# A change to a kernel

A Trainium2 kernel in Tile for eight cores. Each change is traced through the code before it is run; then its result is given, and at the end why.

## The inputs

From the reference program:

~~~python
kernel_name = 'mk_recurrent_d1_jaxref_r4_57ef6a'
~~~

The reference program's inputs, by name, type and shape, before any split over the cores:

~~~text
L0_attn_x: bfloat16 [4, 1024, 256]
L0_attn_Wq: bfloat16 [256, 1024]
L0_attn_bq: bfloat16 [1024]
L0_attn_Wkv: bfloat16 [256, 256]
L0_attn_bkv: bfloat16 [256]
L0_attn_Wo: bfloat16 [1024, 256]
L0_ffn_router_w: bfloat16 [256, 8]
L0_ffn_router_b: bfloat16 [8]
L0_ffn_w1: bfloat16 [8, 256, 1024]
L0_ffn_b1: bfloat16 [8, 1024]
L0_ffn_w2: bfloat16 [8, 1024, 256]
L0_ffn_b2: bfloat16 [8, 256]
~~~

## The kernel

This version passes the check below. Parts that the changes do not touch are left out, as marked.

~~~python
import math
import ml_dtypes
import numpy as np
import concourse.bass as bass
import concourse.tile as tile
from concourse import libnrt, mybir
dt = mybir.dt
AF = mybir.ActivationFunctionType
ALU = mybir.AluOpType
AX = mybir.AxisListType
BF, F16, F32, I32, U32 = dt.bfloat16, dt.float16, dt.float32, dt.int32, dt.uint32
T, D, H, HD, E, FF = 1024, 256, 8, 128, 8, 1024
NB = T // 128
CAP = 512
SCALE = 1.0 / math.sqrt(HD)
NEG = -1.0e30
ROW = D // 2 + 3
def input_shard_spec():
    return {"L0_attn_x": (("core_a", "core_b"), None, None)}
def _tables():
    pos = np.arange(T, dtype=np.float32)[:, None]
    inv = np.exp(-math.log(10000.0) * np.arange(0, HD, 2, dtype=np.float32) / HD).astype(np.float32)
# ... lines 23 to 37 left out
def kernel(tc, ins, outs):
# ... lines 39 to 42 left out
    half = pid % 2
# ... lines 44 to 48 left out
    with (
        tc.sbuf_pool(name="const", bufs=1) as cp,
        tc.sbuf_pool(name="work", bufs=2) as wp,
        tc.tile_pool(name="dr", bufs=1, space=bass.MemoryType.DRAM) as dp,
        tc.psum_pool(name="ps_v", bufs=3) as ps_v,
        tc.psum_pool(name="ps_t", bufs=1) as ps_t,
    ):
        V = nc.vector
        ps_s_cm = tc.psum_pool(name="ps_s", bufs=2)
        ps_s = ps_s_cm.__enter__()
        xk = cp.tile([128, NB, D], BF, name="xk", tag="ba")
# ... lines 60 to 64 left out
        vec = cp.tile([128, 128], BF, name="vec")
        V.memset(vec[:], 0.0)
        wact = cp.tile([128, 1], F32, name="wact")
        V.memset(wact[:], 0.0)
        nc.scalar.activation(wact[:], wact[:], AF.Sqrt)
        eps = cp.tile([128, 1], F32, name="eps")
        V.memset(eps[:], 1e-5)
        wkv = cp.tile([128, 2, 256], BF, name="wkv")
        nc.sync.dma_start(out=wkv[:], in_=ins["L0_attn_Wkv"][:, :].rearrange("(k p) n -> p k n", p=128))
        wq = cp.tile([128, 2, 1024], BF, name="wq", tag="bb")
        nc.sync.dma_start(out=wq[:], in_=ins["L0_attn_Wq"][:, :].rearrange("(k p) n -> p k n", p=128))
        nc.scalar.dma_start(out=vec[0:8, :], in_=ins["L0_attn_bq"][:].rearrange("(a b) -> a b", b=128))
        nc.scalar.dma_start(out=vec[8:10, :], in_=ins["L0_attn_bkv"][:].rearrange("(a b) -> a b", b=128))
        nc.scalar.dma_start(out=vec[10:74, :], in_=ins["L0_ffn_b1"][:, :].rearrange("e (a b) -> (e a) b", b=128))
        nc.scalar.dma_start(out=vec[74:90, :], in_=ins["L0_ffn_b2"][:, :].rearrange("e (a b) -> (e a) b", b=128))
        peq = cp.tile([128, 512], F16, name="peq")
        nc.sync.dma_start(out=peq[:], in_=pe_q_d[bass.ds(half, 1)].rearrange("s p n -> (s p) n"))
        pek = cp.tile([128, T], F16, name="pek", tag="pk")
        nc.sync.dma_start(out=pek[:], in_=pe_k_d[:, :])
        maskb = cp.tile([128, 192], BF, name="maskb")
        nc.sync.dma_start(out=maskb[:], in_=mask_d[bass.ds(half, 1)].rearrange("s p n -> (s p) n"))
        bvb = cp.tile([128, HD], BF, name="bvb")
        nc.sync.dma_start(out=bvb[:], in_=ins["L0_attn_bkv"][HD:2 * HD].partition_broadcast(128))
        wo = cp.tile([128, H, D], BF, name="wo")
        w1 = cp.tile([128, E, 2, FF], BF, name="w1")
        w2 = cp.tile([128, E, 8, D], BF, name="w2")
        xo = cp.tile([128, 4, D], BF, name="xo")
        nc.sync.dma_start(out=xo[:], in_=x[0].rearrange("(t p s) d -> s p t d", p=128, s=2)[bass.ds(half, 1)].rearrange("s p t d -> (s p) t d"))
        rw = cp.tile([128, 2, E], BF, name="rw")
        nc.sync.dma_start(out=rw[:], in_=ins["L0_ffn_router_w"][:, :].rearrange("(k p) e -> p k e", p=128))
        rb = cp.tile([128, E], BF, name="rb")
        nc.sync.dma_start(out=rb[:], in_=ins["L0_ffn_router_b"][:].partition_broadcast(128))
        def load_experts(es):
            for e in es:
                nc.sync.dma_start(out=w1[:, e], in_=ins["L0_ffn_w1"][e].rearrange("(k p) n -> p k n", p=128))
                nc.sync.dma_start(out=w2[:, e], in_=ins["L0_ffn_w2"][e].rearrange("(c p) n -> p c n", p=128))
        load_experts(range(4))
        nc.sync.dma_start(out=wo[:], in_=ins["L0_attn_Wo"][:, :].rearrange("(h p) n -> p h n", p=128))
        warm = cp.tile([128, 512], BF, name="warm")
        V.memset(warm[:], 0.0)
        wps0 = ps_t.tile([128, 512], F32, name="wps0", tag="pt")
        for i in range(14):
            nc.tensor.matmul(wps0[:], lhsT=warm[:, 0:128], rhs=warm[:], start=True, stop=True)
        mhalf = cp.tile([128, 12], F32, name="mhalf")
        nc.gpsimd.memset(mhalf[:], -0.5)
        id16 = cp.tile([128, 128], F16, name="id16")
        nc.gpsimd.memset(id16[:], 1.0)
        nc.gpsimd.affine_select(out=id16[:], in_=id16[:], pattern=[[-1, 128]], compare_op=ALU.is_equal, fill=0.0, base=0, channel_multiplier=1)
        idb = cp.tile([128, 128], BF, name="idb")
        nc.gpsimd.tensor_copy(out=idb[:], in_=id16[:])
        ones = cp.tile([128, 128], BF, name="ones")
        nc.gpsimd.memset(ones[:], 1.0)
        mv = cp.tile([128, 12, 2], F32, name="mv")
        rstd = cp.tile([128, 12], F32, name="rstd")
        nmr = cp.tile([128, 12], F32, name="nmr")
        xn = cp.tile([128, NB, D], F16, name="xn", tag="bc")
        xnof = cp.tile([128, 4, ROW], F32, name="xnof")
        xno = xnof[:, :, 0:D // 2].bitcast(BF)
        iot = cp.tile([128, 512], F16, name="iot")
        nc.gpsimd.iota(iot[:], pattern=[[1, 512]], base=0, channel_multiplier=0, allow_small_or_imprecise_dtypes=True)
        slot = cp.tile([128, NB], F32, name="slot")
        nc.gpsimd.iota(slot[:], pattern=[[128, NB]], base=0, channel_multiplier=1, allow_small_or_imprecise_dtypes=True)
        nc.gpsimd.iota(xnof[:, :, D // 2 + 2], pattern=[[128, 4]], base=0, channel_multiplier=1, allow_small_or_imprecise_dtypes=True)
        tri = cp.tile([128, 128], BF, name="tri")
        nc.gpsimd.affine_select(out=tri[:], in_=ones[:], pattern=[[1, 128]], compare_op=ALU.is_gt, fill=0.0, base=0, channel_multiplier=-1)
        io8 = cp.tile([128, E], F32, name="io8")
        nc.gpsimd.iota(io8[:], pattern=[[1, E]], base=0, channel_multiplier=0, allow_small_or_imprecise_dtypes=True)
        sc = [cp.tile([128, 16], F32, name=f"sc{i}") for i in range(4)]
        for i in range(4):
            nc.gpsimd.memset(sc[i][:], 0.0)
        xnT = cp.tile([128, 2, T], F16, name="xnT", tag="bd")
        kT = cp.tile([128, T], F16, name="kT")
        v = cp.tile([128, NB, HD + 1], BF, name="v")
        nc.gpsimd.memset(v[:, :, HD:HD + 1], 1.0)
        vt = cp.tile([128, 128], F32, name="vt")
        q16 = cp.tile([128, NB, H, 64], F16, name="q16")
        h64 = half * 64
        def ln_stats(src, base, js):
            ln_aggr(ln_moments(src, base, js))
        def ln_moments(src, base, js):
            sts = []
            for j in js:
                st = wp.tile([128, 6], F32, name="st", bufs=4)
                V.bn_stats(out=st[:], in_=src[:, j, :])
                sts.append((base + j, st))
            return sts
        def ln_aggr(sts):
            for j, st in sts:
                V.bn_aggr(out=mv[:, j, :], in_=st[:])
        def ln_rstd(base):
            ve = wp.tile([128, 4], F32, name="ve")
            V.tensor_scalar(out=ve[:], in0=mv[:, base:base + 4, 1], scalar1=1e-5, scalar2=None, op0=ALU.add)
            nc.gpsimd.tensor_tensor(out=rstd[:, base:base + 4], in0=ve[:], in1=mhalf[:, base:base + 4], op=ALU.pow)
        def ln_apply(src, dst, base, eng=V, js=range(4)):
            for j in js:
                eng.tensor_scalar(out=dst[:, j, :], in0=src[:, j, :], scalar1=mv[:, base + j, 0:1], scalar2=rstd[:, base + j:base + j + 1], op0=ALU.subtract, op1=ALU.mult)
        def ln_first():
            nc.scalar.activation(rstd[:, 4:8], mv[:, 4:8, 1], AF.Sqrt, bias=eps[:, 0:1])
            V.reciprocal(out=rstd[:, 4:8], in_=rstd[:, 4:8])
            V.scalar_tensor_tensor(out=nmr[:, 7:8], in0=mv[:, 7:8, 0], scalar=-1.0, in1=rstd[:, 7:8], op0=ALU.mult, op1=ALU.mult)
            nc.scalar.activation(xn[:, 7, :], xk[:, 7, :], AF.Identity, scale=rstd[:, 7:8], bias=nmr[:, 7:8])
            ln_apply(xk[:, 4:8, :], xn[:, 4:8, :], 4, V, range(3))
        def xn_transpose(g):
            if g:
                tps = [ps_s.tile([128, 2, 1024], F16, name="tp", tag="sp")[:, 0, 0:512].rearrange("p (k n) -> p k n", k=2) for _ in range(2)]
            else:
                both = ps_v.tile([128, 2, 512], F16, name="tp", tag="pv")
                tps = [both[:, :, 256 * i:256 * i + 256] for i in range(2)]
            for j in range(4):
                for k in range(2):
                    nc.tensor.transpose(tps[j // 2][:, k, 128 * (j % 2):128 * (j % 2) + 128], xn[:, 4 * g + j, 128 * k:128 * k + 128], id16[:])
            if g:
                nc.scalar.copy(xnT[:, :, 512:768], tps[0])
                V.tensor_copy(out=xnT[:, :, 768:1024], in_=tps[1])
            else:
                return both
        kps, vpss, qps = {}, {}, {}
        def kproj(g):
            kp = kps[g] = ps_v.tile([128, 512], F32, name="kp", tag="pv")
            for k in range(2):
                nc.tensor.matmul(kp[:], lhsT=wkv[:, k, 0:128], rhs=xnT[:, k, 512 * g:512 * g + 512], start=(k == 0), stop=(k == 1))
        def kbias(g):
            V.scalar_tensor_tensor(out=kT[:, 512 * g:512 * g + 512], in0=kps[g][:], scalar=vt[:, 8:9], in1=pek[:, 512 * g:512 * g + 512], op0=ALU.add, op1=ALU.add)
        def qproj(g, h2, pool, tag, acts, heads=(0, 1)):
            qp = pool.tile([128, 2, 512 if tag == "sp" else 256], F32, name="qp", tag=tag)
            for a in heads:
                hd = 2 * h2 + a
                act = hd in acts
                qv = qp[:, a, 0:256].rearrange("p (m c) -> p m c", c=64)
                for k in range(2):
                    nc.tensor.matmul(qv, lhsT=wq[:, k, 128 * hd:128 * hd + 128], rhs=xnT[:, k, 512 * g:512 * g + 512].rearrange("p (m c) -> p m c", c=128)[:, :, bass.ds(h64, 64)], start=(k == 0), stop=(k == 1 and not (act and g)))
                if act and g:
                    nc.tensor.matmul(qp[:, a, 0:256], lhsT=id16[:], rhs=peq[:, 256 * g:256 * g + 256], start=False, stop=True)
                qps[g, hd] = qp, act
        def qbias(g, h2, aa=(0, 1)):
            for a in aa:
                hd = 2 * h2 + a
                qp, act = qps[g, hd]
                qv = qp[:, a, 0:256].rearrange("p (m c) -> p m c", c=64)
                if act:
                    nc.scalar.activation(q16[:, 4 * g:4 * g + 4, hd, :], qv, AF.Identity, bias=vt[:, hd:hd + 1])
                else:
                    V.scalar_tensor_tensor(out=q16[:, 4 * g:4 * g + 4, hd, :], in0=qv, scalar=vt[:, hd:hd + 1], in1=peq[:, 256 * g:256 * g + 256].rearrange("p (m c) -> p m c", c=64), op0=ALU.add, op1=ALU.add)
        def q_positions(m0, m1):
            qv = q16[:, m0:m1, 0:4, :]
            V.tensor_tensor(out=qv, in0=qv, in1=peq[:, 64 * m0:64 * m1].rearrange("p (m c) -> p m c", c=64).unsqueeze(2).to_broadcast([128, m1 - m0, 4, 64]), op=ALU.add)
        def vproj(g):
            vp = vpss[g] = ps_v.tile([128, 4, 128], F32, name="vp", tag="pv")
            for j in range(4):
                for k in range(2):
                    nc.tensor.matmul(vp[:, j, :], lhsT=xnT[:, k, 512 * g + 128 * j:512 * g + 128 * j + 128], rhs=wkv[:, k, 128:256], start=(k == 0), stop=(k == 1))
        def vbias(g):
            V.tensor_tensor(out=v[:, 4 * g:4 * g + 4, 0:HD], in0=vpss[g][:], in1=bvb[:].unsqueeze(1).to_broadcast([128, 4, HD]), op=ALU.add)
        maskT = cp.tile([128, H, 64], BF, name="maskT")
        yTe = [cp.tile([128, 2, CAP], BF, name=f"yTe{i}") for i in range(2)]
        xsT = cp.tile([128, 2, T + CAP], BF, name="xsT")
        yT = cp.tile([128, 2, T + CAP], BF, name="yT")
        xdr = dp.tile([T, ROW], F32, name="xdr")
        pT0 = cp.tile([128, 1, 512], BF, name="pT0")
        aT = cp.tile([128, H, NB, 64], BF, name="aT")
        s_sb = cp.tile([128, 4, D], BF, name="s_sb")
        rcall = cp.tile([128, NB, 4], F32, name="rcall")
        negc = cp.tile([128, 1], F32, name="negc")
        steps = []
        for m in range(NB - 1, 0, -1):
            js = [7, 4, 5, 6, 0, 1, 2, 3] if m == 7 else [m] + list(range(m))
            for i in range(0, m + 1, 2):
                steps.append((m, js[i:i + 2]))
        sidx = {m: [i for i, st_ in enumerate(steps) if st_[0] == m] for m in range(1, NB)}
        place = {(m, j): 2 * (i - sidx[m][0]) + a for i, (m, js) in enumerate(steps) for a, j in enumerate(js)}
        place[0, 0] = 0
        pts, pvs, ans, atps = {}, {}, {}, {}
        def shift():
            cps_ = ps_t.tile([128, 128], F32, name="csc", tag="pt")
            nc.tensor.matmul(cps_[:], lhsT=kT[:, 768:896], rhs=q16[:, 7, 0:2, :].rearrange("p a c -> p (a c)"), start=True, stop=True)
            cm = cp.tile([128, 1], BF, name="cm")
            V.tensor_reduce(out=cm[:], in_=cps_[:], op=ALU.max, axis=AX.X)
            return cm
        def shift_mean(cm):
            cps = ps_t.tile([128, 1], F32, name="cps", tag="pt")
            nc.tensor.matmul(cps[:], lhsT=ones[:], rhs=cm[:], start=True, stop=True)
            V.tensor_scalar(out=negc[:], in0=cps[:], scalar1=-1.1 * SCALE / 128.0, scalar2=None, op0=ALU.mult)
        sps = {}
        def products(i, h0, h1):
            m, js = steps[i]
            if h0 == 0:
                sps[i] = ps_s.tile([128, 2, 512], F32, name="sp")
            for a, j in enumerate(js):
                nc.tensor.matmul(sps[i][:, a, 64 * h0:64 * h1], lhsT=kT[:, 128 * j:128 * j + 128], rhs=q16[:, m, h0:h1, :].rearrange("p a c -> p (a c)"), start=True, stop=True)
        def scores(i):
            products(i, 0, H)
            exponentials(i)
        def exponentials(i):
            m, js = steps[i]
            sp = sps[i]
            p0 = 2 * (i - sidx[m][0])
            if p0 == 0:
                pts[m] = wp.tile([128, NB, 512], BF, name="pt", tag="hh", bufs=3)
            n = len(js)
            nc.scalar.activation(pts[m][:, p0:p0 + n, :], sp[:, 0:n, :], AF.Exp, bias=negc[:, 0:1], scale=SCALE)
        def diag(m):
            V.tensor_tensor(out=pts[m][:, 0, :], in0=pts[m][:, 0, :], in1=maskT[:].rearrange("p a c -> p (a c)"), op=ALU.mult)
        def values(m, u):
            p = u // 2
            if u % 2 == 0:
                pvs[m, p] = ps_v.tile([128, 2, HD + 1], F32, name=f"pv{p}", tag="pv")
            pv = pvs[m, p]
            for j in list(range(m)) + [m]:
                nc.tensor.matmul(pv[:, u % 2, :], lhsT=pts[m][:, place[m, j], 128 * u:128 * u + 128], rhs=v[:, j, :], start=(j == 0), stop=(j == m))
        def norm(m, p):
            pv = pvs[m, p]
            rc = rcall[:, m, 2 * p:2 * p + 2]
            V.reciprocal(out=rc, in_=pv[:, :, HD])
            an = wp.tile([128, 2, HD], BF, name=f"an{p}", bufs=3)
            V.tensor_tensor(out=an[:], in0=pv[:, :, 0:HD], in1=rc.unsqueeze(2).to_broadcast([128, 2, HD]), op=ALU.mult)
            ans[m, p] = an
        def turn(m):
            tp = atps[m] = ps_t.tile([128, 4, 128], BF, name="atp", tag="pt")
            for u in range(4):
                nc.tensor.transpose(tp[:, u, :], ans[m, u // 2][:, u % 2, :], idb[:])
        def keep_turned(m):
            (V.tensor_copy if m > 3 or m == 1 else nc.scalar.copy)(out=aT[:, :, m, :], in_=atps[m][:].rearrange("p u (h c) -> p (u h) c", h=2))
        FB = {}
        def first_block(stage):
            if stage == 0:
                sp = ps_v.tile([128, 4, 128], F32, name="sp0", tag="pv")
                for u in range(4):
                    nc.tensor.matmul(sp[:, u, :], lhsT=q16[:, 0, 2 * u:2 * u + 2, :].rearrange("p a c -> p (a c)"), rhs=kT[:, 0:128], start=True, stop=False)
                    nc.tensor.matmul(sp[:, u, :], lhsT=idb[:], rhs=maskb[:, 0:128], start=False, stop=True)
                FB["sp"] = sp
            elif stage == 1:
                sp = FB["sp"]
                nm = FB["nm"] = cp.tile([128, 4], F32, name="nm0")
                V.tensor_reduce(out=nm[:], in_=sp[:], op=ALU.max, axis=AX.X, negate=True)
                V.tensor_scalar(out=nm[:], in0=nm[:], scalar1=SCALE, scalar2=None, op0=ALU.mult)
            elif stage == 2:
                pr = FB["pr"] = cp.tile([128, 4, 128], BF, name="pr0")
                for u in range(4):
                    nc.scalar.activation(pr[:, u, :], FB["sp"][:, u, :], AF.Exp, bias=FB["nm"][:, u:u + 1], scale=SCALE)
            elif stage == 3:
                tp = FB["tp"] = ps_v.tile([128, 4, 128], BF, name="ptp0", tag="pv")
                for u in range(4):
                    nc.tensor.transpose(tp[:, u, :], FB["pr"][:, u, :], idb[:])
            else:
                V.tensor_copy(out=pT0[:, 0, :], in_=FB["tp"][:].rearrange("p u c -> p (u c)"))
                pts[0] = pT0
        def attn_exact_all():
            pT = cp.tile([128, NB, 512], F16, name="pT", tag="cs")
            slide = cp.tile([128, 15, 128], BF, name="slide")
# ... lines 314 to 317 left out
            with tc.For_i(1, NB) as m:
                for hp in range(4):
                    sps = []
                    mx2 = wp.tile([128, 2], F32, name="mx2")
                    for a in range(2):
                        sp = P["h"].tile([128, 512], F32, name="spx", tag="hp")
                        lhsT = q16[:, bass.ds(m, 1), 2 * hp:2 * hp + 2, :].rearrange("p m a c -> p (m a c)")
                        nc.tensor.matmul(sp[:], lhsT=lhsT, rhs=kT[:, 512 * a:512 * a + 512], start=True, stop=False)
                        nc.tensor.matmul(sp[:], lhsT=idb[:], rhs=sv[:, bass.ds((7 - m) * 128 + 512 * a, 512)], start=False, stop=True)
                        V.tensor_reduce(out=mx2[:, a:a + 1], in_=sp[:], op=ALU.max, axis=AX.X)
                        sps.append(sp)
                    nm = wp.tile([128, 1], F32, name="nm")
                    V.tensor_reduce(out=nm[:], in_=mx2[:], op=ALU.max, axis=AX.X, negate=True)
                    V.tensor_scalar(out=nm[:], in0=nm[:], scalar1=SCALE, scalar2=None, op0=ALU.mult)
                    pr = cp.tile([128, T], F16, name="pr", tag="pk")
                    sm = wp.tile([128, 2], F32, name="sm")
                    for a in range(2):
                        nc.scalar.activation(pr[:, 512 * a:512 * a + 512], sps[a][:], AF.Exp, bias=nm[:, 0:1], scale=SCALE, accum_out=sm[:, a:a + 1])
                    rc = wp.tile([128, 1], F32, name="rc")
                    V.tensor_reduce(out=rc[:], in_=sm[:], op=ALU.add, axis=AX.X)
                    V.reciprocal(out=rc[:], in_=rc[:])
                    V.tensor_scalar(out=pr[:], in0=pr[:], scalar1=rc[:, 0:1], scalar2=None, op0=ALU.mult)
                    tp = ps_t.tile([128, NB, 128], F16, name="ptp", tag="pt")
                    for j in range(NB):
                        nc.tensor.transpose(tp[:, j, :], pr[:, 128 * j:128 * j + 128], id16[:])
                    V.tensor_copy(out=pT[:, :, 128 * hp:128 * hp + 128], in_=tp[:])
                ap_ = ps_v.tile([128, 512], F32, name="apx", tag="pv")
                for j in range(NB):
                    nc.tensor.matmul(ap_[:], lhsT=v[:, j, 0:HD], rhs=pT[:, j, :], start=(j == 0), stop=(j == NB - 1))
                V.tensor_copy(out=aT[:, :, bass.ds(m, 1), :].rearrange("p h m c -> p h (m c)"), in_=ap_[:].rearrange("p (h c) -> p h c", c=64))
        S4 = [128, 4, E]
        R = {}
        def router_turn():
            op_ = R["op"] = ps_t.tile([128, 2, 512], BF, name="op_", tag="pt")
            for t in range(4):
                for k in range(2):
                    nc.tensor.transpose(op_[:, k, 128 * t:128 * t + 128], xo[:, t, 128 * k:128 * k + 128], idb[:])
        def router_turned():
            R["xoT"] = xoT = cp.tile([128, 2, 512], BF, name="xoT", tag="fin")
            nc.scalar.copy(xoT[:], R["op"][:])
        def router_mm():
            rp = R["rp"] = ps_t.tile([128, 5, E], F32, name="rp", tag="pt")
            for k in range(2):
                nc.tensor.matmul(rp[:, 4, :], lhsT=ones[:], rhs=rw[:, k, :], start=(k == 0), stop=(k == 1))
            for t in range(4):
                for k in range(2):
                    nc.tensor.matmul(rp[:, t, :], lhsT=R["xoT"][:, k, 128 * t:128 * t + 128], rhs=rw[:, k, :], start=(k == 0), stop=(k == 1))
        def router_top(*others):
            others = list(others)
            def other():
                if others:
                    others.pop(0)()
            rs_ = cp.tile([128, 5, E], F32, name="rs_")
            V.tensor_copy(out=rs_[:], in_=R["rp"][:])
            lg = cp.tile(S4, F32, name="lg")
            tmp = cp.tile(S4, F32, name="tmp")
            V.tensor_tensor(out=tmp[:], in0=rs_[:, 4:5, :].to_broadcast(S4), in1=mv[:, 8:12, 0:1].to_broadcast(S4), op=ALU.mult)
            other()
            V.tensor_tensor(out=lg[:], in0=rs_[:, 0:4, :], in1=tmp[:], op=ALU.subtract)
            other()
            V.tensor_tensor(out=lg[:], in0=lg[:], in1=rstd[:, 8:12].unsqueeze(2).to_broadcast(S4), op=ALU.mult)
            other()
            V.tensor_tensor(out=lg[:], in0=lg[:], in1=rb[:].unsqueeze(1).to_broadcast(S4), op=ALU.add)
            other()
            R["mx"] = mx = cp.tile([128, 4, 8], F32, name="mx")
            ix = cp.tile([128, 4, 8], U32, name="ix")
            for t in range(4):
                V.max(out=mx[:, t, :], in_=lg[:, t, :])
            for t in range(4):
                V.max_index(out=ix[:, t, :], in_max=mx[:, t, :], in_values=lg[:, t, :])
            other()
            ixf = cp.tile([128, 4, 2], F32, name="ixf")
            V.tensor_copy(out=ixf[:], in_=ix[:, :, 0:2])
            other()
            R["oh"] = oh = [cp.tile(S4, F32, name=f"oh{i}") for i in range(2)]
            for i in range(2):
                V.tensor_tensor(out=oh[i][:], in0=io8[:].unsqueeze(1).to_broadcast(S4), in1=ixf[:, :, i:i + 1].to_broadcast(S4), op=ALU.is_equal)
            V.tensor_tensor(out=xnof[:, :, D // 2 + 1], in0=mx[:, :, 1], in1=mx[:, :, 0], op=ALU.subtract)
            R["keep"] = keep = cp.tile(S4, BF, name="keep")
            V.tensor_tensor(out=keep[:], in0=oh[0][:], in1=oh[1][:], op=ALU.add)
        def router_count():
            keep = R["keep"]
            cpz = R["cpz"] = ps_t.tile([128, 5, E], F32, name="cpz", tag="pt")
            for t in range(4):
                for u in range(t):
                    nc.tensor.matmul(cpz[:, t, :], lhsT=ones[:], rhs=keep[:, u, :], start=(u == 0), stop=False)
                nc.tensor.matmul(cpz[:, t, :], lhsT=tri[:], rhs=keep[:, t, :], start=(t == 0), stop=True)
            for t in range(4):
                nc.tensor.matmul(cpz[:, 4, :], lhsT=ones[:], rhs=keep[:, t, :], start=(t == 0), stop=(t == 3))
        def router_slots(*others):
            others = list(others)
            def other():
                if others:
                    others.pop(0)()
# ... lines 412 to 416 left out
            R["ni"] = ni = cp.tile([128, 16], I32, name="ni")
            base = sc[3][:, 7:15]
            pos = cp.tile(S4, F32, name="pos")
            V.tensor_tensor(out=pos[:], in0=cpz[:, 0:4, :], in1=base.unsqueeze(1).to_broadcast(S4), op=ALU.add)
            R["si"] = []
            pf = [xnof[:, :, D // 2], cp.tile([128, 4], F32, name="pf1")[:]]
            for i in range(2):
                V.tensor_tensor(out=oh[i][:], in0=oh[i][:], in1=pos[:], op=ALU.mult)
            for i in range(2):
                V.tensor_reduce(out=pf[i], in_=oh[i][:], op=ALU.add, axis=AX.X)
            for i in range(2):
                si = cp.tile([128, 4], U32, name=f"si{i}")
                V.tensor_copy(out=si[:], in_=pf[i])
                R["si"].append(si)
            sent = []
            for t in range(4):
                for i in range(2):
                    d = nc.gpsimd.indirect_dma_start(out=xdr[:, :], out_offset=bass.IndirectOffsetOnAxis(ap=R["si"][i][:, t:t + 1], axis=0), in_=xnof[:, t, :], in_offset=None)
                    for p in sent:
                        tc.declare_no_dep(d.ins, p.ins, reason="the slots of all scatters are distinct rows")
                    sent.append(d)
            V.tensor_scalar(out=ni[:, 0:8], in0=sc[0][:, 8:16], scalar1=1.0, scalar2=None, op0=ALU.max)
            V.tensor_copy(out=ni[:, 8:16], in_=base)
            R["xg"] = xg = cp.tile([128, 8, ROW], F32, name="xg")
            rd = nc.sync.dma_start(out=xg[:], in_=xdr[:, :].rearrange("(c p) d -> p c d", p=128))
            for p in sent:
                tc.add_manual_dep(rd.ins, p.ins.name, mybir.DependencyInfo(mybir.DependencyClass.Sync, mybir.DependencyReason.DATA), reason="reads the rows of every scatter")
            load_experts(range(4, E))
        CS = {}
        def gates(stage):
            xgf = R["xg"][:, :, D // 2:ROW]
            if stage == 0:
                R["first"] = cp.tile([128, NB], F32, name="first")
                V.tensor_tensor(out=R["first"][:], in0=xgf[:, :, 0], in1=slot[:], op=ALU.is_equal)
                R["ge"] = cp.tile([128, NB], F32, name="ge")
                nc.scalar.activation(R["ge"][:], xgf[:, :, 1], AF.Exp)
                R["gt"], R["tok"] = cp.tile([128, NB], F32, name="gt"), xgf[:, :, 2]
                R["rs"] = cp.tile([128, NB], F32, name="rs")
            first, ge, gt, rs = R["first"][:], R["ge"][:], R["gt"][:], R["rs"][:]
            if stage == 1:
                V.tensor_scalar(out=rs, in0=ge, scalar1=1.0, scalar2=None, op0=ALU.add)
                V.tensor_tensor(out=gt, in0=first, in1=ge, op=ALU.mult)
            if stage == 2:
                V.reciprocal(out=rs, in_=rs)
                V.tensor_tensor(out=gt, in0=first, in1=gt, op=ALU.subtract)
            if stage == 3:
                V.tensor_tensor(out=gt, in0=gt, in1=ge, op=ALU.add)
            if stage == 4:
                V.tensor_tensor(out=gt, in0=gt, in1=rs, op=ALU.mult)
        def gate_cols(c):
            if c == 0:
                CS["cs"] = cp.tile([128, NB, 4, 128], F16, name="cs", tag="cs")
            V.tensor_scalar(out=CS["cs"][:, c].rearrange("p t c -> p (t c)"), in0=iot[:], scalar1=R["tok"][:, c:c + 1], scalar2=R["gt"][:, c:c + 1], op0=ALU.is_equal, op1=ALU.mult)
        xtps = {}
        def dispatch(i):
            tp = xtps[i] = ps_v.tile([128, 2, 512], BF, name="xtp", tag="pv")
            for k in range(2):
                for c in range(4):
                    nc.tensor.transpose(tp[:, k, 128 * c:128 * c + 128], R["xg"][:, 4 * i + c, 64 * k:64 * k + 64].bitcast(BF), idb[:])
        def dispatched(i):
            if i == 0:
                V.tensor_copy(out=xsT[:, :, 0:512], in_=xtps[0][:])
            else:
                nc.scalar.copy(xsT[:, :, 512:1024], xtps[1][:])
        engs = {"pe": nc.tensor, "act": nc.scalar, "dve": nc.vector}
        ET = {"pe": mybir.EngineType.PE, "act": mybir.EngineType.Activation, "dve": mybir.EngineType.DVE}
        regs, bases = {}, {}
        def load_counts():
            why = "counts are clamped to at least 1 and at most 512 tokens route to one expert"
            _, cv = nc.values_load_multi_w_load_instructions(R["ni"][0:1, 0:8], engines=list(ET.values()), min_val=1, max_val=CAP, skip_runtime_bounds_check_because=why)
            _, bv = nc.values_load_multi_w_load_instructions(R["ni"][0:1, 8:16], engines=list(ET.values()) + [mybir.EngineType.Pool], min_val=0, max_val=T, skip_runtime_bounds_check_because="prefix sums of the counts, which add up to 1024")
            for nm, eng in engs.items():
                for e0 in (0, 4):
                    rr_ = [eng.shape_register(e0 + i) for i in range(4)]
                    eng.move_shape(rr_, [[(1, cv[e0 + i])] for i in range(4)])
                    for i in range(4):
                        regs[nm, e0 + i] = rr_[i]
            for e in range(E):
                bases[e] = bv[e]
        def dyn(ap, nm, e):
            return ap.shape_from_register(regs[nm, e])
        hhs, xss, P = {}, {}, {}
        def fetch(e):
            xss[e] = wp.tile([128, 2, CAP], BF, name="xs", bufs=4)
            eng = nc.gpsimd if e > 0 else V
            eng.tensor_copy(out=xss[e][:], in_=xsT[:, :, bass.ds(bases[e], CAP)])
        def up(e, c2):
            if c2 == 0:
                hhs[e] = wp.tile([128, 8, CAP], BF, name="hh", tag="hh", bufs=3)
            hh = hhs[e]
            for a in range(2):
                c = 2 * c2 + a
                hp = P["h"].tile([128, CAP], F32, name="hp", tag="hp")
                for k in range(2):
                    nc.tensor.matmul(dyn(hp[:], "pe", e), lhsT=w1[:, e, k, 128 * c:128 * c + 128], rhs=dyn(xss[e][:, k, :], "pe", e), start=(k == 0), stop=(k == 1))
                b = vt[:, 10 + 8 * e + c:11 + 8 * e + c]
                if a == 0:
                    nc.scalar.activation(dyn(hh[:, c, :], "act", e), dyn(hp[:], "act", e), AF.Relu, bias=b)
                else:
                    V.tensor_scalar(out=dyn(hh[:, c, :], "dve", e), in0=dyn(hp[:], "dve", e), scalar1=b, scalar2=0.0, op0=ALU.add, op1=ALU.max)
        yps = {}
        def down(e, k, hf):
            if hf == 0:
                yps[e, k] = ps_v.tile([128, CAP], F32, name="yp", tag="pv")
            yp = yps[e, k]
            for c in range(4 * hf, 4 * hf + 4):
                nc.tensor.matmul(dyn(yp[:], "pe", e), lhsT=w2[:, e, c, 128 * k:128 * k + 128], rhs=dyn(hhs[e][:, c, :], "pe", e), start=(c == 0), stop=(c == 7))
            if hf == 1:
                b = vt[:, 74 + 2 * e + k:75 + 2 * e + k]
                if k == 0:
                    nc.scalar.activation(dyn(yTe[e % 2][:, k, :], "act", e), dyn(yp[:], "act", e), AF.Identity, bias=b)
                else:
                    V.tensor_scalar(out=dyn(yTe[e % 2][:, k, :], "dve", e), in0=dyn(yp[:], "dve", e), scalar1=b, scalar2=None, op0=ALU.add)
        def collect(e):
            (nc.gpsimd if e < E - 2 else V).tensor_copy(out=yT[:, :, bass.ds(bases[e], CAP)], in_=yTe[e % 2][:])
        def collect_last(k):
            V.tensor_copy(out=yT[:, k, bass.ds(bases[E - 1], CAP)], in_=yTe[(E - 1) % 2][:, k, :])
        def range_test():
            rcv = rcall[:].rearrange("p m u -> p (m u)")
            okt = [cp.tile([128, NB * 4], BF, name=f"okt{i}") for i in range(2)]
            nc.gpsimd.tensor_scalar(out=okt[0][:], in0=rcv, scalar1=1e-35, scalar2=None, op0=ALU.is_ge)
            nc.gpsimd.tensor_scalar(out=okt[1][:], in0=rcv, scalar1=1e25, scalar2=None, op0=ALU.is_le)
            nc.gpsimd.tensor_tensor(out=okt[0][:], in0=okt[0][:], in1=okt[1][:], op=ALU.mult)
            R["okb"] = okt[0]
        def range_flag():
            okp = ps_t.tile([128, NB * 4], F32, name="okp", tag="pt")
            nc.tensor.matmul(okp[:], lhsT=ones[:], rhs=R["okb"][:], start=True, stop=True)
            least = cp.tile([128, 1], F32, name="least")
            V.tensor_reduce(out=least[:], in_=okp[:], op=ALU.min, axis=AX.X)
            bad = cp.tile([128, 1], I32, name="bad")
            V.tensor_scalar(out=bad[:], in0=least[:], scalar1=127.5, scalar2=None, op0=ALU.is_lt)
            R["bad"] = bad
        wpss = {}
        def proj(t, h0=0, h1=H):
            if h0 == 0:
                wpss[t] = ps_v.tile([128, D], F32, name="wps", tag="pv")
            wps = wpss[t]
            for hd in range(h0, h1):
                nc.tensor.matmul(wps[:], lhsT=aT[:, hd, 2 * t:2 * t + 2, :].rearrange("p m c -> p (m c)"), rhs=wo[:, hd, :], start=(hd == 0), stop=(hd == H - 1))
            if h1 == H:
                nc.scalar.mul(s_sb[:, t, :], wps[:], 0.5)
        ms = tc.manual_schedule()
        ms.__enter__()
        for i in range(2):
            nc.gpsimd.memset(yTe[i][:], 0.0)
        nc.gpsimd.memset(xsT[:, :, T:], 0.0)
        ln_stats(xk[:, 4:8, :], 4, range(4))
        st0 = ln_moments(xk[:, 0:4, :], 0, (0,))
# ... lines 565 to 568 left out
        vps = ps_t.tile([128, 128], BF, name="vps", tag="pt")
        nc.tensor.transpose(vps[:], vec[:], idb[:])
        V.tensor_copy(out=vt[:], in_=vps[:])
        st2 = ln_moments(xk[:, 0:4, :], 0, (2, 3))
# ... lines 573 to 575 left out
        ln_rstd(0)
        nc.gpsimd.tensor_tensor(out=nmr[:, 0:4], in0=mv[:, 0:4, 0], in1=rstd[:, 0:4], op=ALU.mult)
        nc.gpsimd.tensor_scalar(out=nmr[:, 0:4], in0=nmr[:, 0:4], scalar1=-1.0, scalar2=None, op0=ALU.mult)
        ln_apply(xk[:, 0:4, :], xn[:, 0:4, :], 0, nc.gpsimd, (2,))
        nc.gpsimd.tensor_copy(out=maskT[:], in_=maskb[:, 128:192].unsqueeze(1).to_broadcast([128, H, 64]))
        kproj(1)
        kbias(1)
# ... lines 583 to 585 left out
        qbias(1, 1)
        qproj(1, 2, ps_v, "pv", (4, 5))
        qbias(1, 2)
        cm = shift()
        ln_stats(xo[:], 8, (0,))
        qproj(1, 3, ps_v, "pv", (6,), (0,))
        qproj(1, 3, ps_v, "pv", (), (1,))
        qbias(1, 3)
        nc.scalar.activation(xn[:, 3, :], xk[:, 3, :], AF.Identity, scale=rstd[:, 3:4], bias=nmr[:, 3:4])
# ... lines 595 to 598 left out
        for i in range(2):
            products(i, 4, H)
            exponentials(i)
        ln_stats(xo[:], 8, (1, 2))
        tp = xn_transpose(0)
        V.tensor_copy(out=xnT[:, :, 0:512], in_=tp[:])
        router_turn()
        router_turned()
        vproj(1)
        kproj(0)
        ln_stats(xo[:], 8, (3,))
        ln_rstd(8)
        ln_apply(xo[:], xno, 8, nc.gpsimd)
        kbias(0)
        vbias(1)
        qproj(0, 0, ps_v, "pv", (0, 1))
        def b(f, *a):
            return lambda: f(*a)
        def clear_recv():
            for t in range(4):
                recv.append(cp.tile([128, 8, D], BF, name=f"recv{t}", tag="b" + "abcd"[t]))
                nc.gpsimd.memset(recv[t][:], 0.0)
        recv = []
        qlo = [b(qbias, 0, h2, (a,)) for h2 in range(4) for a in range(2)]
        between = [
            [b(router_mm), b(qbias, 0, 0)],
            [b(qproj, 0, 1, ps_v, "pv", (2, 3)), b(qbias, 0, 1), b(vproj, 0), b(router_top, b(diag, 7), b(lambda: None), b(vbias, 0))],
            [b(qproj, 0, 2, ps_v, "pv", ())],
            [b(qproj, 0, 3, ps_v, "pv", ()), *qlo[4:6]],
            [b(router_count), b(values, 7, 0), b(router_slots, b(lambda: None), b(diag, 6))],
            [b(values, 7, 1), *qlo[6:8], b(q_positions, 0, 1), b(norm, 7, 0), b(clear_recv)],
            [b(values, 7, 2)],
            [b(values, 7, 3), b(first_block, 0), b(norm, 7, 1)],
            [b(values, 6, 0), b(values, 6, 1), b(first_block, 1), b(diag, 5)],
            [b(turn, 7), b(norm, 6, 0), b(first_block, 2), b(keep_turned, 7), b(values, 6, 2), b(load_counts)],
            [b(values, 6, 3), b(norm, 6, 1), b(q_positions, 1, 4)],
            [b(values, 5, 0), b(values, 5, 1), b(first_block, 3), b(diag, 4)],
            [b(turn, 6), b(norm, 5, 0), b(keep_turned, 6), b(first_block, 4), b(values, 5, 2)],
            [b(values, 5, 3), b(norm, 5, 1), b(values, 0, 0), b(values, 0, 1)],
            [b(values, 4, 0), b(values, 4, 1), b(diag, 3), b(norm, 0, 0), b(norm, 4, 0)],
            [b(values, 4, 2), b(values, 4, 3), b(turn, 5), b(keep_turned, 5), b(norm, 4, 1)],
            [b(values, 3, 0), b(values, 3, 1), b(dispatch, 0), b(norm, 3, 0), b(diag, 2), b(dispatched, 0)],
            [b(values, 3, 2), b(values, 3, 3), b(dispatch, 1), b(norm, 3, 1), b(gates, 0), b(turn, 4), b(dispatched, 1), b(keep_turned, 4), b(proj, 3)],
            [b(fetch, 0), b(diag, 1), b(values, 0, 2), b(values, 0, 3), b(values, 2, 0), b(values, 2, 1), b(values, 2, 2), b(values, 2, 3), b(norm, 0, 1), b(norm, 2, 0), b(fetch, 1), b(norm, 2, 1), b(turn, 3), b(keep_turned, 3)],
        ]
        for i, fs in enumerate(between):
            if i > 14 and i + 2 < len(steps):
# ... lines 646 to 652 left out
        ps_s_cm.__exit__(None, None, None)
        ps_h_cm = tc.psum_pool(name="ps_h", bufs=4)
        P["h"] = ps_h_cm.__enter__()
        up(0, 0)
        up(0, 1)
        for u in range(4):
            values(1, u)
        norm(1, 0)
        turn(0)
        keep_turned(0)
        proj(2, 0, 4)
        up(0, 2)
        norm(1, 1)
        turn(2)
        keep_turned(2)
        proj(2, 4, H)
        up(0, 3)
        fetch(2)
        fetch(3)
        ncs = 0
        for e in range(E):
            if 4 <= e + 3 < E:
                fetch(e + 3)
            for c2 in range(4):
                if e + 1 < E:
                    up(e + 1, c2)
                down(e, c2 // 2, c2 % 2)
                if e > 1 and c2 == (0 if e < E - 1 else 1):
                    collect(e - 1)
                if c2 == 1 and e == 0:
                    turn(1)
                    keep_turned(1)
                if c2 == 2 and e == 0:
                    range_test()
                if c2 == 3 and e == 0:
                    range_flag()
                if e == 1:
                    gates(c2 + 1)
                if e == E - 1 and c2 == 2:
                    collect_last(0)
                if (c2 == 0 and 2 <= e < 7) or (c2 == 2 and 2 <= e < 5):
                    gate_cols(ncs)
                    ncs += 1
# ... lines 696 to 701 left out
        yr = cp.tile([128, 8, D], BF, name="yr")
        def y_rows(k, c0, n, eng, pool, tag):
            tp = pool.tile([128, n, 128], BF, name="ytp", tag=tag)
            for c in range(n):
                nc.tensor.transpose(tp[:, c, :], yT[:, k, 128 * (c0 + c):128 * (c0 + c) + 128], idb[:])
            eng(yr[:, c0:c0 + n, 128 * k:128 * k + 128], tp[:])
        def dve_copy(o, i):
            V.tensor_copy(out=o, in_=i)
        proj(0, 0, 4)
        y_rows(0, 0, 4, nc.scalar.copy, P["h"], "hp")
        y_rows(0, 4, 4, dve_copy, P["h"], "hp")
        y_rows(1, 0, 2, dve_copy, P["h"], "hp")
        y_rows(1, 2, 2, nc.scalar.copy, P["h"], "hp")
        y_rows(1, 4, 2, dve_copy, ps_v, "pv")
        y_rows(1, 6, 2, nc.scalar.copy, ps_t, "pt")
        fin = cp.tile([128, 4, D], BF, name="fin", tag="fin")
        ov = out[:, :, :].rearrange("b (t p s) d -> t p b (s d)", t=4, s=2)
        for t in (3, 2, 1, 0):
            parts = [(0, 128), (128, 256)] if t == 3 else [(0, 256)]
            for a, z in parts:
                o2 = P["h"].tile([128, z - a], F32, name="o2", tag="hp")
                for c in range(8):
                    nc.tensor.matmul(o2[:], lhsT=CS["cs"][:, c, t, :], rhs=yr[:, c, a:z], start=(c == 0), stop=(c == 7))
                th = wp.tile([128, D], F32, name="th")
                nc.scalar.activation(th[:, a:z], o2[:], AF.Tanh, scale=0.5)
                u = wp.tile([128, D], BF, name="u")
# ... lines 728 to 753 left out
~~~

## The check

Each version is built for the chip and then run in the instruction-level simulator with its race detector on. The run must end, and the outputs must be finite and agree with the reference within bounds. A version can fail by a data race, a semaphore race, a deadlock, NaN or inf, wrong values, a read of memory that it has not written, or a refusal by the build. The simulator fills memory that was never written with NaN and refuses most reads of bytes that still belong to an earlier tile. Tile gives a tile its slot at its first write; tiles of one tag take their slots in the order in which the code first writes them, while other ready work may be reordered; a deadlock over slots is found when the kernel is built.

## Change 1, to the kernel above

~~~diff
--- before.py
+++ after.py
@@ -94,12 +94,19 @@
         nc.sync.dma_start(out=rw[:], in_=ins["L0_ffn_router_w"][:, :].rearrange("(k p) e -> p k e", p=128))
         rb = cp.tile([128, E], BF, name="rb")
         nc.sync.dma_start(out=rb[:], in_=ins["L0_ffn_router_b"][:].partition_broadcast(128))
-        def load_experts(es):
-            for e in es:
-                nc.sync.dma_start(out=w1[:, e], in_=ins["L0_ffn_w1"][e].rearrange("(k p) n -> p k n", p=128))
-                nc.sync.dma_start(out=w2[:, e], in_=ins["L0_ffn_w2"][e].rearrange("(c p) n -> p c n", p=128))
-        load_experts(range(4))
+        xoT = cp.tile([128, 2, 512], BF, name="xoT", tag="fin")
+        nc.sync.dma_start_transpose(out=xoT[:], in_=x[0].rearrange("(n s) d -> s n d", s=2)[bass.ds(half, 1)].rearrange("s n d -> (s n) d"))
+        def load_w1(e):
+            nc.sync.dma_start(out=w1[:, e], in_=ins["L0_ffn_w1"][e].rearrange("(k p) n -> p k n", p=128))
+        def load_w2(e):
+            nc.sync.dma_start(out=w2[:, e], in_=ins["L0_ffn_w2"][e].rearrange("(c p) n -> p c n", p=128))
+        for e in range(4):
+            load_w1(e)
+            load_w2(e)
         nc.sync.dma_start(out=wo[:], in_=ins["L0_attn_Wo"][:, :].rearrange("(h p) n -> p h n", p=128))
+        load_w1(4)
+        load_w2(4)
+        load_w1(5)
         warm = cp.tile([128, 512], BF, name="warm")
         V.memset(warm[:], 0.0)
         wps0 = ps_t.tile([128, 512], F32, name="wps0", tag="pt")
@@ -221,7 +228,7 @@
         yT = cp.tile([128, 2, T + CAP], BF, name="yT")
         xdr = dp.tile([T, ROW], F32, name="xdr")
         pT0 = cp.tile([128, 1, 512], BF, name="pT0")
-        aT = cp.tile([128, H, NB, 64], BF, name="aT")
+        aT = cp.tile([128, NB, H, 64], BF, name="aT")
         s_sb = cp.tile([128, 4, D], BF, name="s_sb")
         rcall = cp.tile([128, NB, 4], F32, name="rcall")
         negc = cp.tile([128, 1], F32, name="negc")
@@ -275,15 +282,11 @@
             pv = pvs[m, p]
             rc = rcall[:, m, 2 * p:2 * p + 2]
             V.reciprocal(out=rc, in_=pv[:, :, HD])
-            an = wp.tile([128, 2, HD], BF, name=f"an{p}", bufs=3)
-            V.tensor_tensor(out=an[:], in0=pv[:, :, 0:HD], in1=rc.unsqueeze(2).to_broadcast([128, 2, HD]), op=ALU.mult)
-            ans[m, p] = an
+            if p == 0:
+                ans[m] = wp.tile([128, 4, HD], BF, name="an", bufs=6)
+            V.tensor_tensor(out=ans[m][:, 2 * p:2 * p + 2, :], in0=pv[:, :, 0:HD], in1=rc.unsqueeze(2).to_broadcast([128, 2, HD]), op=ALU.mult)
         def turn(m):
-            tp = atps[m] = ps_t.tile([128, 4, 128], BF, name="atp", tag="pt")
-            for u in range(4):
-                nc.tensor.transpose(tp[:, u, :], ans[m, u // 2][:, u % 2, :], idb[:])
-        def keep_turned(m):
-            (V.tensor_copy if m > 3 or m == 1 else nc.scalar.copy)(out=aT[:, :, m, :], in_=atps[m][:].rearrange("p u (h c) -> p (u h) c", h=2))
+            nc.sync.dma_start_transpose(out=aT[:, m].rearrange("p (u h) c -> p u (h c)", h=2), in_=ans[m][:].rearrange("p u d -> p (u d)"))
         FB = {}
         def first_block(stage):
             if stage == 0:
@@ -344,24 +347,16 @@
                 ap_ = ps_v.tile([128, 512], F32, name="apx", tag="pv")
                 for j in range(NB):
                     nc.tensor.matmul(ap_[:], lhsT=v[:, j, 0:HD], rhs=pT[:, j, :], start=(j == 0), stop=(j == NB - 1))
-                V.tensor_copy(out=aT[:, :, bass.ds(m, 1), :].rearrange("p h m c -> p h (m c)"), in_=ap_[:].rearrange("p (h c) -> p h c", c=64))
+                V.tensor_copy(out=aT[:, bass.ds(m, 1)].rearrange("p m h c -> p (m h c)"), in_=ap_[:])
         S4 = [128, 4, E]
         R = {}
-        def router_turn():
-            op_ = R["op"] = ps_t.tile([128, 2, 512], BF, name="op_", tag="pt")
-            for t in range(4):
-                for k in range(2):
-                    nc.tensor.transpose(op_[:, k, 128 * t:128 * t + 128], xo[:, t, 128 * k:128 * k + 128], idb[:])
-        def router_turned():
-            R["xoT"] = xoT = cp.tile([128, 2, 512], BF, name="xoT", tag="fin")
-            nc.scalar.copy(xoT[:], R["op"][:])
         def router_mm():
             rp = R["rp"] = ps_t.tile([128, 5, E], F32, name="rp", tag="pt")
             for k in range(2):
                 nc.tensor.matmul(rp[:, 4, :], lhsT=ones[:], rhs=rw[:, k, :], start=(k == 0), stop=(k == 1))
             for t in range(4):
                 for k in range(2):
-                    nc.tensor.matmul(rp[:, t, :], lhsT=R["xoT"][:, k, 128 * t:128 * t + 128], rhs=rw[:, k, :], start=(k == 0), stop=(k == 1))
+                    nc.tensor.matmul(rp[:, t, :], lhsT=xoT[:, k, 128 * t:128 * t + 128], rhs=rw[:, k, :], start=(k == 0), stop=(k == 1))
         def router_top(*others):
             others = list(others)
             def other():
@@ -428,7 +423,7 @@
                 si = cp.tile([128, 4], U32, name=f"si{i}")
                 V.tensor_copy(out=si[:], in_=pf[i])
                 R["si"].append(si)
-            sent = []
+            sent = R["sent"] = []
             for t in range(4):
                 for i in range(2):
                     d = nc.gpsimd.indirect_dma_start(out=xdr[:, :], out_offset=bass.IndirectOffsetOnAxis(ap=R["si"][i][:, t:t + 1], axis=0), in_=xnof[:, t, :], in_offset=None)
@@ -437,14 +432,18 @@
                     sent.append(d)
             V.tensor_scalar(out=ni[:, 0:8], in0=sc[0][:, 8:16], scalar1=1.0, scalar2=None, op0=ALU.max)
             V.tensor_copy(out=ni[:, 8:16], in_=base)
-            R["xg"] = xg = cp.tile([128, 8, ROW], F32, name="xg")
-            rd = nc.sync.dma_start(out=xg[:], in_=xdr[:, :].rearrange("(c p) d -> p c d", p=128))
-            for p in sent:
-                tc.add_manual_dep(rd.ins, p.ins.name, mybir.DependencyInfo(mybir.DependencyClass.Sync, mybir.DependencyReason.DATA), reason="reads the rows of every scatter")
-            load_experts(range(4, E))
+        def read_back():
+            R["xg"] = xg = cp.tile([128, 8, 3], F32, name="xg")
+            rds = [
+                nc.sync.dma_start_transpose(out=xsT[:, :, 0:T], in_=xdr[:, 0:D // 2].bitcast(BF)),
+                nc.sync.dma_start(out=xg[:], in_=xdr[:, D // 2:ROW].rearrange("(c p) d -> p c d", p=128)),
+            ]
+            for rd in rds:
+                for p in R["sent"]:
+                    tc.add_manual_dep(rd.ins, p.ins.name, mybir.DependencyInfo(mybir.DependencyClass.Sync, mybir.DependencyReason.DATA), reason="reads the rows of every scatter")
         CS = {}
         def gates(stage):
-            xgf = R["xg"][:, :, D // 2:ROW]
+            xgf = R["xg"][:]
             if stage == 0:
                 R["first"] = cp.tile([128, NB], F32, name="first")
                 V.tensor_tensor(out=R["first"][:], in0=xgf[:, :, 0], in1=slot[:], op=ALU.is_equal)
@@ -467,17 +466,6 @@
             if c == 0:
                 CS["cs"] = cp.tile([128, NB, 4, 128], F16, name="cs", tag="cs")
             V.tensor_scalar(out=CS["cs"][:, c].rearrange("p t c -> p (t c)"), in0=iot[:], scalar1=R["tok"][:, c:c + 1], scalar2=R["gt"][:, c:c + 1], op0=ALU.is_equal, op1=ALU.mult)
-        xtps = {}
-        def dispatch(i):
-            tp = xtps[i] = ps_v.tile([128, 2, 512], BF, name="xtp", tag="pv")
-            for k in range(2):
-                for c in range(4):
-                    nc.tensor.transpose(tp[:, k, 128 * c:128 * c + 128], R["xg"][:, 4 * i + c, 64 * k:64 * k + 64].bitcast(BF), idb[:])
-        def dispatched(i):
-            if i == 0:
-                V.tensor_copy(out=xsT[:, :, 0:512], in_=xtps[0][:])
-            else:
-                nc.scalar.copy(xsT[:, :, 512:1024], xtps[1][:])
         engs = {"pe": nc.tensor, "act": nc.scalar, "dve": nc.vector}
         ET = {"pe": mybir.EngineType.PE, "act": mybir.EngineType.Activation, "dve": mybir.EngineType.DVE}
         regs, bases = {}, {}
@@ -552,7 +540,7 @@
                 wpss[t] = ps_v.tile([128, D], F32, name="wps", tag="pv")
             wps = wpss[t]
             for hd in range(h0, h1):
-                nc.tensor.matmul(wps[:], lhsT=aT[:, hd, 2 * t:2 * t + 2, :].rearrange("p m c -> p (m c)"), rhs=wo[:, hd, :], start=(hd == 0), stop=(hd == H - 1))
+                nc.tensor.matmul(wps[:], lhsT=aT[:, 2 * t:2 * t + 2, hd, :], rhs=wo[:, hd, :], start=(hd == 0), stop=(hd == H - 1))
             if h1 == H:
                 nc.scalar.mul(s_sb[:, t, :], wps[:], 0.5)
         ms = tc.manual_schedule()
@@ -602,8 +590,6 @@
         ln_stats(xo[:], 8, (1, 2))
         tp = xn_transpose(0)
         V.tensor_copy(out=xnT[:, :, 0:512], in_=tp[:])
-        router_turn()
-        router_turned()
         vproj(1)
         kproj(0)
         ln_stats(xo[:], 8, (3,))
@@ -630,16 +616,16 @@
             [b(values, 7, 2)],
             [b(values, 7, 3), b(first_block, 0), b(norm, 7, 1)],
             [b(values, 6, 0), b(values, 6, 1), b(first_block, 1), b(diag, 5)],
-            [b(turn, 7), b(norm, 6, 0), b(first_block, 2), b(keep_turned, 7), b(values, 6, 2), b(load_counts)],
+            [b(turn, 7), b(norm, 6, 0), b(first_block, 2), b(values, 6, 2), b(load_counts)],
             [b(values, 6, 3), b(norm, 6, 1), b(q_positions, 1, 4)],
             [b(values, 5, 0), b(values, 5, 1), b(first_block, 3), b(diag, 4)],
-            [b(turn, 6), b(norm, 5, 0), b(keep_turned, 6), b(first_block, 4), b(values, 5, 2)],
+            [b(turn, 6), b(read_back), b(load_w2, 5), b(load_w1, 6), b(norm, 5, 0), b(first_block, 4), b(values, 5, 2)],
             [b(values, 5, 3), b(norm, 5, 1), b(values, 0, 0), b(values, 0, 1)],
             [b(values, 4, 0), b(values, 4, 1), b(diag, 3), b(norm, 0, 0), b(norm, 4, 0)],
-            [b(values, 4, 2), b(values, 4, 3), b(turn, 5), b(keep_turned, 5), b(norm, 4, 1)],
-            [b(values, 3, 0), b(values, 3, 1), b(dispatch, 0), b(norm, 3, 0), b(diag, 2), b(dispatched, 0)],
-            [b(values, 3, 2), b(values, 3, 3), b(dispatch, 1), b(norm, 3, 1), b(gates, 0), b(turn, 4), b(dispatched, 1), b(keep_turned, 4), b(proj, 3)],
-            [b(fetch, 0), b(diag, 1), b(values, 0, 2), b(values, 0, 3), b(values, 2, 0), b(values, 2, 1), b(values, 2, 2), b(values, 2, 3), b(norm, 0, 1), b(norm, 2, 0), b(fetch, 1), b(norm, 2, 1), b(turn, 3), b(keep_turned, 3)],
+            [b(values, 4, 2), b(values, 4, 3), b(turn, 5), b(load_w2, 6), b(norm, 4, 1)],
+            [b(values, 3, 0), b(values, 3, 1), b(norm, 3, 0), b(diag, 2)],
+            [b(values, 3, 2), b(values, 3, 3), b(norm, 3, 1), b(gates, 0), b(turn, 4), b(load_w1, 7), b(proj, 3)],
+            [b(fetch, 0), b(diag, 1), b(values, 0, 2), b(values, 0, 3), b(values, 2, 0), b(values, 2, 1), b(values, 2, 2), b(values, 2, 3), b(norm, 0, 1), b(norm, 2, 0), b(fetch, 1), b(norm, 2, 1), b(turn, 3), b(load_w2, 7)],
         ]
         for i, fs in enumerate(between):
             if i > 14 and i + 2 < len(steps):
@@ -659,12 +645,10 @@
             values(1, u)
         norm(1, 0)
         turn(0)
-        keep_turned(0)
         proj(2, 0, 4)
         up(0, 2)
         norm(1, 1)
         turn(2)
-        keep_turned(2)
         proj(2, 4, H)
         up(0, 3)
         fetch(2)
@@ -681,7 +665,6 @@
                     collect(e - 1)
                 if c2 == 1 and e == 0:
                     turn(1)
-                    keep_turned(1)
                 if c2 == 2 and e == 0:
                     range_test()
                 if c2 == 3 and e == 0:
~~~

### Trace

1. The diff, hunk by hunk.
 - Loads: `xoT` (tag "fin") is filled by `dma_start_transpose` from `x`. `load_experts` splits into `load_w1` and `load_w2`; experts 0-4 and `w1[5]` load at the start.
 - `aT` goes from `[128, H, NB, 64]` to `[128, NB, H, 64]`.
 - `norm` and `turn`: one tile `an` `[128, 4, HD]` with bufs=6 replaces an0/an1 with bufs=3; `turn` becomes an SBUF-to-SBUF DMA transpose. `keep_turned` goes.
 - `attn_exact_all`: the write into `aT` is re-indexed. `router_turn`/`router_turned` go, and `router_mm` reads `xoT`.
 - `router_slots`: `sent` is kept in `R`. `read_back` transposes `xdr` into `xsT` and reads three columns into a smaller `xg`. `gates` re-indexes; `dispatch`/`dispatched` go.
 - `proj`: `lhsT` becomes `aT[:, 2*t:2*t+2, hd, :]`. The schedule lists are edited to match.

2. `xoT`. The source is `x[0]` as "(n s) d -> s n d", one s, so [512, 256]; the row is 2n+half. The old path transposed `xo[:, t, 128k:...]`, where xo[p, t] is row 2(128t+p)+half, into column 128t+p of block k. New n = 128t+p gives the same row, and out[p, k, n] = in[n, 128k+p] is the same layout. The dtype is BF, as `xo` takes `x` by a plain sync DMA. Is the transfer legal? The Trainium skill's DMA page asks for HWDGE, an SBUF destination, 2-byte elements, a partition count that is a multiple of 16 and 32-byte alignment in SBUF. The issuer is sync, the rows are 512 and block k starts at 1024k bytes within the tile. Those conditions hold. Tag "fin" has one slot: `xoT` is last read in `router_mm`, at trip 0 of `between`, and `fin` is written near the end.

3. Experts. At the start: w1 0..5 and w2 0..4. Later: `load_w2 5`, `load_w1 6` (trip 12), `load_w2 6` (15), `load_w1 7` (17), `load_w2 7` (18). All sixteen appear once. The first read of w1[:, 5] is `up(5, ...)` at e=4, and w2[:, 7] is read at e=7. Each write precedes its read in program order, so a tracked dependency orders it.

4. `turn(m)`. in = ans[m] as [128, 512]; out = aT[:, m] as [128, 4, 128]. Element out[d, u, p] = ans[p, u, d], with p = 64h+c going to head 2u+h, column c. The old path did tp[d, u, p], then "p u (h c) -> p (u h) c" into aT[:, 2u+h, m, c]. The contents agree under the new axis order. The view "p (u h) c -> p u (h c)" merges contiguous axes. The offset m*1024 bytes within the tile keeps 32-byte alignment; each u block starts 256 bytes on.

5. Do all eight turns come after both halves of their norm? m=7: norms at trips 5 and 7, turn 9. m=6: norms 9 and 10, turn 12. m=5: norms 12 and 13, turn 15. m=4: norms 14 and 15, turn 17. m=3: norms 16 and 17, turn 18. m=0: norms 14 and 18, turn after the loop. m=2: both norms in trip 18, turn later. m=1: `norm(1, 0)`, `norm(1, 1)`, turn in e=0. Since `ans[m]` is created at p == 0, every p == 1 call finds it.

6. Slots of "an". First writes go in order 7, 6, 5, 0, 4, 3, 2, 1. The first six take the six slots. The seventh (m=2, trip 18) needs the release of 7, whose reader is `turn(7)` at trip 9. The eighth (m=1) needs `turn(6)` at trip 12. Could SP be stuck ahead of these? Before `turn(7)`, SP holds only loads; before `turn(6)`, only those and `turn(7)`. Neither waits on norm 2 or 1, so no cycle.

7. SP order afterwards: `turn(6)`, `read_back`, loads, `turn(5)`, and so on. `read_back` waits for scatters on Pool, written in trip 4. Those need DVE results of trip 4, none of which needs a later turn. PE's `proj(3)` at trip 17 reads m=6,7, before `read_back` on SP. `proj(2, 0, 4)` reads m=4,5, both issued earlier. No engine waits on an instruction behind its own wait.

8. `proj` semantics. lhsT [128, 2, 64] lists m=2t, 2t+1 then c, the order of the old "p (m c)". Steps are 512 and 1 elements, all within the partition, with 128 columns in all. TensorE reads strided operands, and the SBUF page of the Trainium skill describes operands as step/count pairs, so a two-dim free pattern is encodable. The fallback write, aT[:, m] as (m h c), meets `ap_` columns 128hp+64a+c = 64h+c with h=2hp+a. It matches. Other lines of `attn_exact_all` are left out.

9. `read_back`, transpose half. Source: xdr[:, 0:128] as BF, [1024, 256], row pitch 262 elements. The destination xsT[:, :, 0:T] has block k at 3072k bytes, a multiple of 32. Old: xg[p, c] was row 128c+p, transposed per k into column 128c+p. New: out[p, k, n] = xdr row n, column 128k+p. Same. Are all rows written? `slot` runs over 0..1023, and 512 tokens times two choices fill 1024 distinct rows, as "the slots of all scatters are distinct rows" states.

10. Does anything order the two reads after all eight scatters, since `declare_no_dep` removed edges among these? The loop `for rd in rds: for p in R["sent"]` adds a Sync edge for all sixteen pairs. `R["sent"]` is the list appended to in trip 4, and `read_back` runs in trip 12. The edges are present.

11. Readers. `fetch(0)` in trip 18 reads xsT[base : base+512]; columns from T on come from the Pool memset, lower ones from the transpose. `gates(0)` in trip 17 uses columns 0, 1, 2 of the [128, 8, 3] tile, which are xdr columns 128..130: position, logit difference, token. That matches `xnof` at D//2, +1, +2.

12. Two transposing streams would corrupt each other by the DMA page. All transposes here are issued from `nc.sync`, so there is one stream; the scatters are plain. Do remote writes overlap a transpose? The sends, if any, lie in left-out lines at the end; the last transpose, `turn(1)`, is at e=0, and `proj(0)`, which follows, needs it. Tile also serializes transposes against remote sends.

13. Removed blocks. PSUM tiles op_, atp and xtp go together with their writers and readers, so "pt" and "pv" only lose rotation steps. No printed call of a removed name remains. Space: "an" grows by 3072 bytes per partition, `xg` falls from 4192 to 96; the total shrinks.

14. Weighing: every layout agrees and every new read has its writer. The riskiest new access is the transposed read of `xdr` after unordered scatters, closed by the `add_manual_dep` loop over both reads. What remains is the builder's acceptance of the transpose and lhsT shapes, against which no printed line speaks. The forecast is a pass.

Verdict before the run: it passes the check (chance of passing: 77 in 100).

### Result

The version was refused by the build.

~~~text
AssertionError: matmul: the stationary operand (lhsT) lowers to [[4096, 128], [512, 2], [1, 64]], which must be a [K, M] pattern with exactly one free dimension (got 3 dims including the partition dim); slice or rearrange lhsT so its free dims merge (the compiler back end: "RHS AP can only have one free dimension")
~~~

## Trying a fix

The message refuses the stationary operand of a matmul: partition step 4096, 128 partitions, then two free dimensions, [512, 2] and [1, 64]. These are `aT[:, 2 * t:2 * t + 2, hd, :]` in `proj`. The new `aT` row holds NB * H * 64 = 4096 elements, one m spans H * 64 = 512, and one head 64. After 64 columns the next m starts 512 on, so the dimensions cannot merge. Under the old axis order the step between two m was 64, giving one run of 128. The new `aT` axis order with the new `lhsT` set this off. A repair has to give each matmul one run of 64 columns. Splitting `proj` by m keeps each `turn` a single DMA transpose into contiguous columns. Other printed `lhsT` operands have one free run.

~~~diff
--- before.py
+++ after.py
@@ -541,5 +541,6 @@
             wps = wpss[t]
             for hd in range(h0, h1):
-                nc.tensor.matmul(wps[:], lhsT=aT[:, 2 * t:2 * t + 2, hd, :], rhs=wo[:, hd, :], start=(hd == 0), stop=(hd == H - 1))
+                for i in range(2):
+                    nc.tensor.matmul(wps[64 * i:64 * i + 64, :], lhsT=aT[:, 2 * t + i, hd, :], rhs=wo[:, hd, :], start=(hd == 0), stop=(hd == H - 1))
             if h1 == H:
                 nc.scalar.mul(s_sb[:, t, :], wps[:], 0.5)
~~~

Each `lhsT` is now [128, 64] with one free dimension, and its result lands on output partitions 64i to 64i+63, the rows it had before. The new risk is two accumulation groups open in one bank. They write quadrants 0-1 and 2-3, and the Trainium skill's PSUM page gives a start matmul the clearing of its own quadrants only. Acceptance of an output at partition 64, and of the DMA transposes later in the build, remains open. Chance of passing: 73 in 100.

The patched version passed the check.

The run confirms that the build takes 64-column operands and outputs starting at partition 64, and that the results agree; it was not a chip run. The patch cures the fault for the check. All DMA transposes of the change stay. It gives up one 128-column matmul per head and t: `proj` now issues 64 matmuls over four t, where it issued 32. The try said that a repair has to give each matmul one run of 64 columns. That is too strict, since one run of 128 columns would also meet the message, as the old axis order did. Merging the two blocks in a copy ahead of `proj` would be another way to get such a run, untested.

## Why change 1 failed

The build asks that the free dims of this stationary operand merge into one; that rule comes from the message. In the passing kernel, blocks 2t and 2t+1 of one head lay side by side in `aT`, and "p m c -> p (m c)" made them one run. That axis order, with the merge, protected the line. The runs showed no second fault.

On a chip. The build refuses this version, so no program exists and nothing reaches a chip.

The trace in hindsight. Step 8 went wrong. It wrote the operand out correctly, "Steps are 512 and 1 elements", then closed with "TensorE reads strided operands, and the SBUF page of the Trainium skill describes operands as step/count pairs, so a two-dim free pattern is encodable". That an operand can be encoded in general does not show that the build accepts it in the role of `lhsT`, and the trace did not check that role separately.

The printed code gave a warning: the removed line merged its dims with a `rearrange`, and other multi-dim stationary operands, such as `q16[:, 0, 2 * u:2 * u + 2, :].rearrange("p a c -> p (a c)")`, are merged too, while the moving operand in `qproj` keeps two free dims. The new line dropped the merge.

Step 14 repeated the error: it named the lhsT shape as a remaining risk yet said that no printed line spoke against it. The trace named no second fault, and the patched version passed with the rest of the change in place.

To carry over. When a buffer's axes are reordered or an `lhsT` slice is rewritten, recompute the steps of the slice: without `perf_mode=DoubleRow`, its free dims of size above 1 must merge into one (for nonzero steps, each outer step equal to the next inner count times the next inner step), a demand the build makes of the stationary operand.
